# A change to a kernel

A Trainium2 kernel in raw Bass. Each change is traced through the code before it is run; then its result is given, and at the end why.

## The inputs

From the reference program:

~~~python
kernel_name = 'mk_decoder_preln_d1_seqx_r8_2b5367'
~~~

The reference program's inputs, by name, type and shape:

~~~text
x: float32 [16, 64, 512]
ctx_4096: float32 [16, 64, 512]
mask_1x1xSxS2_ff0: float32 [1, 1, 64, 64]
L0_xattn_Wq: float32 [4096, 512]
L0_xattn_Wk: float32 [1024, 512]
L0_xattn_Wv: float32 [1024, 512]
L0_xattn_Wo: float32 [512, 4096]
L0_xattn_q_norm_w: float32 [128]
L0_xattn_k_norm_w: float32 [128]
L0_ffn_gate_w: float32 [16, 512]
L0_ffn_bias: float32 [16]
L0_ffn_Wg: float32 [16, 256, 512]
L0_ffn_Wu: float32 [16, 256, 512]
L0_ffn_Wd: float32 [16, 512, 256]
L0_ffn_Sg: float32 [256, 512]
L0_ffn_Su: float32 [256, 512]
L0_ffn_Sd: float32 [512, 256]
~~~

## The kernel

This version passes the check below. Parts that the changes do not touch are left out, as marked.

~~~python
from contextlib import ExitStack
import concourse.bass as bass
# ... lines 3 to 8 stand in the diff
P = 128
B, S, D = 16, 64, 512
T = B * S
NT = T // P
KC = D // P
# ... lines 14 to 21 stand in the diff
HALF = D // 2
LG = 8
NJ = HALF // LG
# ... lines 25 to 31 stand in the diff
        def sem(name):
            return ctx.enter_context(nc.semaphore(name))
        ps = ctx.enter_context(nc.psum_tensor("ps", [P, 8, BANK], F32))
        ident = sb("ident", [P, P])
        swap = sb("swap", [P, P])
        blockmask = sb("blockmask", [P, 32])
        ones = sb("ones", [P, P], F16)
# ... lines 39 to 57 left out
        x_res = sb("x_res", [P, NT, D])
        ctx_hi = sb("ctx_hi", [P, KC, T], F16)
        ctx_lo = sb("ctx_lo", [P, KC, T], F16)
        hT_hi = sb("hT_hi", [P, KC, T], F16)
        hT_lo = sb("hT_lo", [P, KC, T], F16)
        reg_x = sb("reg_x", [P, 4096])
        reg_h = sb("reg_h", [P, 4096])
        reg_a = sb("reg_a", [P, 4096])
        reg_b = sb("reg_b", [P, 4096])
        reg_c = sb("reg_c", [P, 4096])
# ... lines 68 to 73 left out
        h_tok = reg_h[:, :].rearrange("p (t d) -> p t d", t=NT)
        def halves(region, n=2048):
# ... lines 76 to 82 left out
        wq_st = sb("wq_st", [P, KC, BANK])
        wq_hi = sb("wq_hi", [P, KC, BANK], F16)
        wq_lo = sb("wq_lo", [P, KC, BANK], F16)
        wkv_st = sb("wkv_st", [P, KC, 2 * HD])
        wkv_hi = sb("wkv_hi", [P, KC, 2 * HD], F16)
        wkv_lo = sb("wkv_lo", [P, KC, 2 * HD], F16)
        wo_st = sb("wo_st", [P, HG, D])
        wo_hi = sb("wo_hi", [P, HG, D], F16)
        wo_lo = sb("wo_lo", [P, HG, D], F16)
        sq32 = sb("sq32", [P, 2, BANK])
        k32 = sb("k32", [P, 2, BANK])
        ksq32 = sb("ksq32", [P, 2, BANK])
        ksq_hi = sb("ksq_hi", [P, 2, BANK], F16)
        ksq_lo = sb("ksq_lo", [P, 2, BANK], F16)
        rk = sb("rk", [P, 2, BANK])
        k_hi = sb("k_hi", [P, T], F16)
        k_lo = sb("k_lo", [P, T], F16)
        v_hi = sb("v_hi", [P, NT, HD], F16)
        v_lo = sb("v_lo", [P, NT, HD], F16)
        rq = sb("rq", [P, 32])
# ... lines 103 to 127 stand in the diff
        stats1, swapped, var_ready, lnvar_ready, rstd_ready = (
            sem("stats1"), sem("swapped"), sem("var_ready"), sem("lnvar_ready"), sem("rstd_ready"))
        h1_done, x_plus_h = sem("h1_done"), sem("x_plus_h")
        qT1_ps, qT1_done = sem("qT1_ps"), sem("qT1_done")
        gram, s1_shift, e1_done, p1_done = sem("gram"), sem("s1_shift"), sem("e1_done"), sem("p1_done")
        msg, x1_done, x1_moved = sem("msg"), sem("x1_done"), sem("x1_moved")
        h_done, hT_ps, hT_hi_done, hT_split = sem("h_done"), sem("hT_ps"), sem("hT_hi_done"), sem("hT_split")
# ... lines 135 to 140 left out
        q_hi_done, sq32_done, sq_hi_done, sq_split, q_split = (
# ... lines 142 to 151 left out
        ln_q, rq_done, ln_k, rk_done, o_added = (
            sem("ln_q"), sem("rq_done"), sem("ln_k"), sem("rk_done"), sem("o_added"))
        gate_hi_done, gate_split, logits, sig_exp, cw_done = (
            sem("gate_hi_done"), sem("gate_split"), sem("logits"), sem("sig_exp"), sem("cw_done"))
        wgu_hi_done, wgu_split, wd_hi_done, wd_split = (
            sem("wgu_hi_done"), sem("wgu_split"), sem("wd_hi_done"), sem("wd_split"))
# ... lines 158 to 163 stand in the diff
            xh_d = x_half.rearrange("p (n l) -> p n l", n=B)
            for j in range(4):
                sp.dma_start(xh[:, 4 * j:4 * j + 4, :], xh_d[:, 4 * j:4 * j + 4, :]).then_inc(x_in[j], 16)
            sp.dma_start(wq_st[:, :, :], wq[0]).then_inc(wq_in, 16)
            sp.dma_start(wkv_st[:, :, :], wkv[0]).then_inc(wkv_in, 16)
            sp.dma_start(wo_st[:, :, :], wo[0]).then_inc(wo_in, 16)
            x_pairs = xh.rearrange("p (t b) l -> p t b l", b=2)
            sp.wait_ge(x1_done, 8)
            for half in range(2):
                for b in range(2):
                    sp.dma_start(x_res[b * S:(b + 1) * S, :, half * HALF:(half + 1) * HALF],
                                 x_pairs[half * S:(half + 1) * S, :, b, :]).then_inc(x1_moved, 16)
            with sp.Fori(1, G) as g:
                sp.wait_ge(wq_split, g * KC)
                sp.dma_start(wq_st[:, :, :], wq[g]).then_inc(wq_in, 16)
                sp.wait_ge(wkv_split, g * 2)
                sp.dma_start(wkv_st[:, :, :], wkv[g]).then_inc(wkv_in, 16)
# ... lines 181 to 198 stand in the diff
            pool.memset(swap[:, :], 0.0).then_inc(zeroed, 1)
            pool.memset(blockmask[:, :], 0.0).then_inc(zeroed, 1)
            pool.memset(ones[:, :], 1.0).then_inc(consts, 1)
            pool.memset(eps_ln[:, :], EPS).then_inc(consts, 1)
            pool.memset(eps_q[:, :], 4096.0 * HD * EPS).then_inc(consts, 1)
            pool.wait_ge(zeroed, 3)
            pool.affine_select(out=ident[:, :], in_=ident[:, :], compare_op=ALU.not_equal, fill=1.0,
                               base=0, pattern=[[-1, P]], channel_multiplier=1).then_inc(consts, 1)
            pool.affine_select(out=swap[:, 0:64], in_=swap[:, 0:64], compare_op=ALU.not_equal, fill=1.0,
                               base=-64, pattern=[[-1, 64]], channel_multiplier=1).then_inc(consts, 1)
            pool.affine_select(out=swap[:, 64:128], in_=swap[:, 64:128], compare_op=ALU.not_equal, fill=1.0,
                               base=0, pattern=[[-1, 64]], channel_multiplier=1).then_inc(consts, 1)
            for q in range(4):
                rows = slice(32 * q, 32 * q + 32)
                pool.wait_ge(consts, 6 + 2 * q)
                pool.affine_select(out=blockmask[rows, 0:16], in_=blockmask[rows, 0:16], compare_op=ALU.is_ge,
                                   fill=NEG, base=15, pattern=[[0, 16]], channel_multiplier=-1).then_inc(consts, 1)
# ... lines 216 to 221 stand in the diff
                                   ALU.subtract).then_inc(ctx_split, 1)
            pool.wait_ge(h1_done, B)
            for j in range(4):
                n = slice(4 * j, 4 * j + 4)
# ... lines 226 to 258 left out
                    k_square_lo(i + 1, 1)
            iteration(-1, False, True, True)
            pool.wait_ge(mask_in, 32)
            with pool.Fori(0, G - 2) as i:
# ... lines 263 to 275 stand in the diff
            act.dma_start(ctx_st, ctx_t.rearrange("p (k t) -> p k t", k=KC)).then_inc(ctx_in, 16)
            act.dma_start(mask_sb[0:S, :], mask).then_inc(mask_in, 16)
            act.dma_start(mask_sb[S:P, :], mask).then_inc(mask_in, 16)
            act.dma_start(norm_sb[:, :], qk_norm).then_inc(small_in, 16)
            act.dma_start(gate_st[:, :, :], gate_t.rearrange("p (k e) -> p k e", k=KC)).then_inc(small_in, 16)
# ... lines 281 to 293 left out
            def wkv_chunk(c):
                act.activation(wkv_hi[:, 2 * c:2 * c + 2, :], wkv_st[:, 2 * c:2 * c + 2, :], ACT.Copy,
                               scale=WS).then_inc(wkv_hi_done, 1)
# ... lines 297 to 413 left out
            iteration(-1, False, True, True)
            with act.Fori(0, G - 2) as i:
                iteration(i, True, True, True)
            iteration(G - 2, True, True, False)
# ... lines 418 to 456 stand in the diff
            def then(ins):
# ... lines 458 to 463 stand in the diff
                    last = dve.bn_stats(bnst[:, n, :], xh[:, n, :])
                then(last)
            for n in range(B):
                last = dve.bn_aggr(mv[:, n, :], bnst[:, n, :])
            last.then_inc(stats1, 1)
# ... lines 469 to 639 left out
            with dve.Fori(0, G - 2) as i:
                iteration(i, True, True, True)
            iteration(G - 2, True, True, False)
            iteration(G - 1, True, False, False)
# ... lines 644 to 660 stand in the diff
            then(dve.tensor_tensor(score[:, :, :], score[:, :, :],
                                   bias_sb[:, :].unsqueeze(1).to_broadcast([P, NT, E]), ALU.add))
# ... lines 663 to 699 stand in the diff
                n = len(terms) * len(chunks)
                m = 0
                for c in chunks:
                    for lhsT, rhs in terms:
                        last = pe.matmul(dst, lhsT(c), rhs(c), start=(m == 0), stop=(m == n - 1))
                        m += 1
                return last
            def parts(lhs_hi, lhs_lo, rhs_hi, rhs_lo):
                return [(lhs_hi, rhs_hi), (lhs_hi, rhs_lo), (lhs_lo, rhs_hi)]
# ... lines 709 to 714 left out
            for jh in range(2):
                for half in range(2):
                    rows = slice(half * S, half * S + S)
# ... lines 718 to 886 left out
            with pe.Fori(1, G - 1) as i:
                iteration(i, True, True)
            iteration(G - 1, True, False)
            transpose_tokens(NT, 4)
            pe.wait_ge(gate_split, 1)
# ... lines 892 to 928 stand in the diff
    import numpy as np
    import concourse.bacc as bacc
    from concourse.bass_utils import run_bass_kernel_spmd
    def chunked(w):
# ... lines 933 to 938 left out
    gu = np.concatenate([np.concatenate([Wg, Sg[None]]), np.concatenate([Wu, Su[None]])], axis=1)
    down = np.concatenate([Wd, Sd[None]])
    arrays = {
# ... lines 942 to 948 left out
        "gate_t": chunked(np.asarray(L0_ffn_gate_w)).reshape(P, KC * E),
        "bias": np.broadcast_to(np.asarray(L0_ffn_bias), (P, E)),
        "wgu": chunked(gu),
        "wd": chunked(down),
    }
# ... lines 954 to 960 stand in the diff
~~~

## The check

Each version is built for the chip and then run in the instruction-level simulator with its race detector on. The run must end, and the outputs must be finite and agree with the reference within bounds. A version can fail by a data race, a semaphore race, a deadlock, NaN or inf, wrong values, a read of memory that it has not written, or a refusal by the build. The simulator fills memory that was never written with NaN and refuses most reads of bytes that still belong to an earlier tile.

## Change 1, to the kernel above

~~~diff
--- before.py
+++ after.py
@@ -3,6 +3,7 @@
 from concourse import mybir
 F32 = mybir.dt.float32
 F16 = mybir.dt.float16
+I32 = mybir.dt.int32
 ALU = mybir.AluOpType
 ACT = mybir.ActivationFunctionType
 AX = mybir.AxisListType
@@ -14,8 +15,17 @@
 H, G, HD = 32, 8, 128
 HG = H // G
 E, I = 16, 256
-NE = E + 1
+TOPK = 4
+SHARED = E
 IC = I // P
+SW = 112
+TS = 2 * SW
+TILES = (T * TOPK + E * (TS - 1)) // TS
+NS = 2 * TILES
+NTK = NT * TOPK
+NJT = -(-T // TS)
+HI8 = 8
+HROW = D + E
 EPS = 1e-5
 WS = 64.0
 NEG = -1e30
@@ -25,7 +35,7 @@
 BANK = 512
 def ev(i, per, j):
     return i * per + (j + 1)
-def decoder_kernel(nc, x_half, ctx_t, mask, wq, wkv, wo, qk_norm, gate_t, bias, wgu, wd, out):
+def decoder_kernel(nc, x_half, ctx_t, mask, wq, wkv, wo, qk_norm, gate_t, bias, wgu, wd, h_rows, out):
     with ExitStack() as ctx:
         def sb(name, shape, dt=F32):
             return ctx.enter_context(nc.sbuf_tensor(name, shape, dt))
@@ -103,25 +113,75 @@
         rowmax = sb("rowmax", [P, 4, 8])
         rowsum = sb("rowsum", [P, 4, 8])
         rowinv = sb("rowinv", [P, 4, 8])
-        wgu_st = reg_c[:, 0:2048].rearrange("p (k n) -> p k n", k=KC)
-        wd_st = reg_c[:, 2048:3072].rearrange("p (k n) -> p k n", k=IC)
-        wgu_hi, wgu_lo = wq_hi, wq_lo
-        wd_hi = wkv_hi[:, :, :].rearrange("p k n -> p (k n)").rearrange("p (k n) -> p k n", k=IC)
-        wd_lo = wkv_lo[:, :, :].rearrange("p k n -> p (k n)").rearrange("p (k n) -> p k n", k=IC)
+        def flat(buf):
+            return buf[:, :, :].rearrange("p k n -> p (k n)")
+        wgu_st = [reg[:, 0:2048].rearrange("p (k n) -> p k n", k=KC) for reg in (reg_c, reg_x)]
+        wd_st = [reg[:, 2048:3072].rearrange("p (k n) -> p k n", k=IC) for reg in (reg_c, reg_x)]
+        wgu_hi, wgu_lo = (wq_hi, wo_hi), (wq_lo, wo_lo)
+        wd_hi = [w.rearrange("p (k n) -> p k n", k=IC) for w in (flat(wkv_hi), reg_x[:, 3072:3584].bitcast(F16))]
+        wd_lo = [w.rearrange("p (k n) -> p k n", k=IC) for w in (flat(wkv_lo), reg_x[:, 3584:4096].bitcast(F16))]
         z_hi = reg_a[:, 0:1024].bitcast(F16).rearrange("p (c t) -> p c t", c=IC)
         z_lo = reg_a[:, 1024:2048].bitcast(F16).rearrange("p (c t) -> p c t", c=IC)
         silu = reg_a[:, 2048:3072].rearrange("p (u n) -> p u n", u=2)
         z32 = reg_a[:, 3072:4096].rearrange("p (u n) -> p u n", u=2)
+        on_b = reg_b[:, 0:NTK * SW // 2].bitcast(F16).rearrange("p (c s) -> p c s", s=SW)
+        on_a = reg_b[:, 2048:2048 + NTK * NS // 2].bitcast(F16).rearrange("p (c s) -> p c s", s=NS)
+        on_tok = flat(wq_st)[:, 0:NTK * NS // 2].bitcast(F16).rearrange("p (c s) -> p c s", s=NS)
+        def pair(region, col, n, dt=F32):
+            words = n if dt == F32 else n // 2
+            return [region[:, col + i * words:col + (i + 1) * words].bitcast(dt) if dt != F32 else
+                    region[:, col + i * words:col + (i + 1) * words] for i in range(2)]
+        tz_hi = [w.rearrange("p (c s) -> p c s", c=IC) for w in pair(reg_b, 0, IC * TS, F16)]
+        tz_lo = [w.rearrange("p (c s) -> p c s", c=IC) for w in pair(reg_b, IC * TS, IC * TS, F16)]
+        tsilu, tz32 = (w.rearrange("p (c s) -> p c s", c=IC) for w in pair(reg_b, 2 * IC * TS, IC * TS))
+        h_slot = [w.rearrange("p (h d) -> p h d", h=2) for w in pair(reg_b, 4 * IC * TS, 2 * HROW)]
+        tT_hi = [w.rearrange("p (k s) -> p k s", k=KC) for w in pair(flat(k32), 0, KC * TS, F16)]
+        tT_lo = [w.rearrange("p (k s) -> p k s", k=KC) for w in pair(flat(ksq32), 0, KC * TS, F16)]
+        y = [w.rearrange("p (h d) -> p h d", h=2) for w in pair(reg_h, 0, 2 * D)]
         score = sb("score", [P, NT, E])
         left = sb("left", [P, NT, E])
         top8 = sb("top8", [P, NT, 8])
-        sel = sb("sel", [P, NT, E])
+        sel = sb("sel", [P, NT, E], F16)
         wsum = sb("wsum", [P, NT])
-        cw = sb("cw", [P, NT, NE])
+        cw = sb("cw", [P, NT, E])
+        below = sb("below", [P, P], F16)
+        row_no = sb("row_no", [P, 1])
+        count_up = sb("count_up", [P, P])
+        tile_steps = sb("tile_steps", [P, NJT])
+        hi_steps = sb("hi_steps", [P, HI8])
+        lo_steps = sb("lo_steps", [P, HI8 - 1])
+        tok_no = sb("tok_no", [P, NT])
+        dump_no = sb("dump_no", [P, NS])
+        before = sb("before", [P, E, E])
+        offs = sb("offs", [P, NT + 1, E])
+        tiles = sb("tiles", [P, E])
+        first_tile = sb("first_tile", [P, E])
+        past_tile = sb("past_tile", [P, E])
+        eid = sb("eid", [P, TILES])
+        eid_int = sb("eid_int", [P, TILES], I32)
+        def carve(buf, *widths):
+            ends = [sum(widths[:i]) for i in range(len(widths) + 1)]
+            return [flat(buf)[:, i:j] for i, j in zip(ends, ends[1:])]
+        tile_cmp, steps_cmp, key, key8 = carve(sq32, TILES * E, NTK * HI8, NT * E, NT * 8)
+        tile_cmp = tile_cmp.rearrange("p (n e) -> p n e", e=E)
+        steps_cmp = steps_cmp.rearrange("p (c j) -> p c j", j=HI8)
+        key = key.rearrange("p (t e) -> p t e", e=E)
+        key8 = key8.rearrange("p (t k) -> p t k", k=8)
+        need, is_eid, slot, slot_hi, slot_lo, slot_rest, slot_a, slot_b, dump, row_f = carve(
+            rk, E * NJT, TILES * E, NTK, NTK, NTK, NTK, NTK, NTK, NS, NS)
+        need = need.rearrange("p (e j) -> p e j", j=NJT)
+        is_eid = is_eid.rearrange("p (n e) -> p n e", e=E)
+        from_row = sb("from_row", [P, NS], I32)
+        to_row = sb("to_row", [P, NS], I32)
+        from_now = sb("from_now", [P, 2, 2], I32)
+        to_now = sb("to_now", [P, 2, 2], I32)
+        cw_cmp = sb("cw_cmp", [P, 2, 2, E])
+        cw_slot = sb("cw_slot", [P, 2, 2])
         x_in = [sem(f"x_in{j}") for j in range(4)]
         ctx_in, mask_in, small_in = sem("ctx_in"), sem("mask_in"), sem("small_in")
         wq_in, wkv_in, wo_in = sem("wq_in"), sem("wkv_in"), sem("wo_in")
-        wgu_in, wd_in = sem("wgu_in"), sem("wd_in")
+        wgu_in = [sem(f"wgu_in{i}") for i in range(2)]
+        wd_in = [sem(f"wd_in{i}") for i in range(2)]
         zeroed, consts, dve_consts = sem("zeroed"), sem("consts"), sem("dve_consts")
         chain = sem("chain")
         ctx_hi_done, ctx_split = sem("ctx_hi_done"), sem("ctx_split")
@@ -158,6 +218,28 @@
         gu_ps, silu_done, z32_done, z_hi_done, z_split = (
             sem("gu_ps"), sem("silu_done"), sem("z32_done"), sem("z_hi_done"), sem("z_split"))
         d_ps, d_added, stored = sem("d_ps"), sem("d_added"), sem("stored")
+        numbers, tables, h_stored, cw_stored = sem("numbers"), sem("tables"), sem("h_stored"), sem("cw_stored")
+        sel_done, rank_ps, eid_done, onehots, slot_ps, rows_done = (
+            sem("sel_done"), sem("rank_ps"), sem("eid_done"), sem("onehots"), sem("slot_ps"), sem("rows_done"))
+        now, scattered = sem("now"), sem("scattered")
+        gathered = [sem(f"gathered{i}") for i in range(2)]
+        tT_ps, tT_hi_done, tT_split, cw_slot_done = sem("tT_ps"), sem("tT_hi_done"), sem("tT_split"), sem("cw_slot_done")
+        tgu_ps, tsilu_done, tz32_done, tz_hi_done, tz_split = (
+            sem("tgu_ps"), sem("tsilu_done"), sem("tz32_done"), sem("tz_hi_done"), sem("tz_split"))
+        cw_cmp_done = sem("cw_cmp_done")
+        td_ps, y_done = sem("td_ps"), sem("y_done")
+        def loaded(r, par):
+            return r * 8 + (8 if par else 16)
+        def slots_read(r, par):
+            return r * 16 + (16 if par else 0)
+        def rounds(eng, step):
+            for r in range(1, 5):
+                step(r, r % 2, r)
+            with eng.Fori(2, TILES // 2 - 1) as m:
+                step(2 * m + 1, 1, 5)
+                step(2 * m + 2, 0, 6)
+            for r in (TILES - 1, TILES):
+                step(r, r % 2, r)
         block = ctx.enter_context(nc.Block())
         @block.sync
         def _(sp):
@@ -181,18 +263,40 @@
                 sp.wait_ge(wo_split, g * HG)
                 sp.dma_start(wo_st[:, :, :], wo[g]).then_inc(wo_in, 16)
             sp.wait_ge(ssq_q_ps, G)
-            sp.dma_start(wgu_st, wgu[0]).then_inc(wgu_in, 16)
-            sp.dma_start(wd_st, wd[0]).then_inc(wd_in, 16)
-            with sp.Fori(1, NE) as e:
-                sp.wait_ge(wgu_split, e * KC)
-                sp.dma_start(wgu_st, wgu[e]).then_inc(wgu_in, 16)
-                sp.wait_ge(wd_split, e * IC)
-                sp.dma_start(wd_st, wd[e]).then_inc(wd_in, 16)
-            out_t = out.rearrange("(t p) d -> p t d", p=P)
+            sp.dma_start(wgu_st[0], wgu[SHARED]).then_inc(wgu_in[0], 16)
+            sp.dma_start(wd_st[0], wd[SHARED]).then_inc(wd_in[0], 16)
+            rows = h_rows.rearrange("(t p) d -> p t d", p=P)
+            sp.wait_ge(h_done, 2 * NT)
+            sp.dma_start(rows[:, :, 0:D], h_tok).then_inc(h_stored, 16)
+            sp.wait_ge(cw_done, 1)
+            sp.dma_start(rows[:, :, D:HROW], cw[:, :, :]).then_inc(h_stored, 16)
+            def load_expert(n, par):
+                e = sp.value_load(eid_int[0:1, bass.ds(n, 1)], min_val=0, max_val=E - 1)
+                return (wgu[bass.ds(e, 1), :, :, :].rearrange("o p k n -> p (o k) n"),
+                        wd[bass.ds(e, 1), :, :, :].rearrange("o p k n -> p (o k) n"))
+            sp.wait_ge(eid_done, 1)
+            for r in (1, 2):
+                gu_src, d_src = load_expert(r - 1, r % 2)
+                if r == 2:
+                    sp.wait_ge(wgu_split, KC * (r - 1))
+                sp.dma_start(wgu_st[r % 2], gu_src).then_inc(wgu_in[r % 2], 16)
+                if r == 2:
+                    sp.wait_ge(wd_split, IC * (r - 1))
+                sp.dma_start(wd_st[r % 2], d_src).then_inc(wd_in[r % 2], 16)
             for t in range(NT):
-                sp.wait_ge(d_added, ev(NE - 1, NT, t))
-                sp.dma_start(out_t[:, t, :], x_res[:, t, :]).then_inc(stored, 16)
-            sp.wait_ge(stored, 16 * NT)
+                sp.wait_ge(d_added, t + 1)
+                sp.dma_start(out[t * P:(t + 1) * P, :], x_res[:, t, :]).then_inc(stored, 16)
+            for i in range(2):
+                sp.dma_start(out[T + i * SW:T + (i + 1) * SW, :], x_res[0:SW, i, :]).then_inc(stored, 16)
+            with sp.Fori(1, TILES // 2) as m:
+                for par in (1, 0):
+                    r = 2 * m + (1 if par else 2)
+                    gu_src, d_src = load_expert(r - 1, par)
+                    sp.wait_ge(wgu_split, (r - 1) * KC)
+                    sp.dma_start(wgu_st[par], gu_src).then_inc(wgu_in[par], 16)
+                    sp.wait_ge(wd_split, (r - 1) * IC)
+                    sp.dma_start(wd_st[par], d_src).then_inc(wd_in[par], 16)
+            sp.wait_ge(scattered, 2 * 16 * TILES)
         @block.gpsimd
         def _(pool):
             pool.memset(ident[:, :], 0.0).then_inc(zeroed, 1)
@@ -216,6 +320,21 @@
                 pool.wait_ge(consts, 7 + 2 * q)
                 pool.affine_select(out=blockmask[rows, 16:32], in_=blockmask[rows, 16:32], compare_op=ALU.is_ge,
                                    fill=NEG, base=-16, pattern=[[0, 16]], channel_multiplier=1).then_inc(consts, 1)
+            pool.wait_ge(consts, 14)
+            iotas = [0]
+            def iota(buf, pattern, base, per_row):
+                if iotas[0]:
+                    pool.wait_ge(numbers, iotas[0])
+                iotas[0] += 1
+                pool.iota(buf, pattern=pattern, base=base, channel_multiplier=per_row,
+                          allow_small_or_imprecise_dtypes=True).then_inc(numbers, 1)
+            iota(count_up[:, :], [[1, P]], 0, 0)
+            iota(row_no[:, :], [[1, 1]], 0, 1)
+            iota(tile_steps[:, :], [[TS, NJT]], 0, 0)
+            iota(hi_steps[:, :], [[HI8 * SW, HI8]], HI8 * SW, 0)
+            iota(lo_steps[:, :], [[SW, HI8 - 1]], SW, 0)
+            iota(tok_no[:, :], [[P, NT]], -T, 1)
+            iota(dump_no[:, :], [[0, TILES], [SW, 2]], 0, 1)
             for c in range(KC):
                 pool.wait_ge(ctx_hi_done, c + 1)
                 pool.tensor_tensor(ctx_lo[:, c, :], ctx_st[:, c, :], ctx_hi[:, c, :],
@@ -263,13 +382,53 @@
                 iteration(i, True, True, True)
             iteration(G - 2, True, True, False)
             iteration(G - 1, True, False, False)
-            with pool.Fori(0, NE) as e:
-                for u in range(4):
-                    pool.wait_ge(z_hi_done, ev(e, 4, u))
-                    c, th = u % 2, u // 2
-                    cols = slice(th * BANK, th * BANK + BANK)
-                    pool.tensor_tensor(z_lo[:, c, cols], z32[:, u % 2, :], z_hi[:, c, cols],
-                                       ALU.subtract).then_inc(z_split, 1)
+            for u in range(4):
+                pool.wait_ge(z_hi_done, u + 1)
+                c, th = u % 2, u // 2
+                cols = slice(th * BANK, th * BANK + BANK)
+                pool.tensor_tensor(z_lo[:, c, cols], z32[:, u % 2, :], z_hi[:, c, cols],
+                                   ALU.subtract).then_inc(z_split, 1)
+            def gather(r, par, copies):
+                pool.tensor_copy(from_now[0:SW, par, :], from_row[0:SW, bass.ds((r - 1) * 2, 2)]).then_inc(now, 1)
+                pool.wait_ge(now, copies)
+                pool.nop(nofuse=True)
+                for h in range(2):
+                    pool.indirect_dma_start(h_slot[par][0:SW, h, :], None, h_rows, bass.IndirectOffsetOnAxis(
+                        ap=from_now[0:SW, par, h:h + 1], axis=0)).then_inc(gathered[par], 16)
+            def scatter(r, par, n, copies):
+                pool.wait_ge(y_done, 2 * r)
+                if n >= 2:
+                    pool.wait_ge(scattered, 32 * (r - 1))
+                pool.nop(nofuse=True)
+                pool.tensor_copy(to_now[0:SW, par, :], to_row[0:SW, bass.ds((r - 1) * 2, 2)]).then_inc(now, 1)
+                pool.wait_ge(now, copies)
+                if n == 1:
+                    pool.wait_ge(stored, 16 * (NT + 2))
+                pool.nop(nofuse=True)
+                for h in range(2):
+                    pool.indirect_dma_start(out, bass.IndirectOffsetOnAxis(ap=to_now[0:SW, par, h:h + 1], axis=0),
+                                            y[par][0:SW, h, :], None, compute_op=ALU.add).then_inc(scattered, 16)
+            def step(r, par, n):
+                ahead = r + 2
+                if n <= TILES - 2:
+                    pool.wait_ge(tT_ps, 2 * r)
+                    pool.nop(nofuse=True)
+                    gather(ahead, par, ahead + (r - 3 if n >= 3 else 0))
+                else:
+                    ahead = TILES
+                if n >= 3:
+                    scatter(r - 2, par, n - 2, ahead + r - 2)
+                for c in range(IC):
+                    pool.wait_ge(tz_hi_done, 2 * (r - 1) + c + 1)
+                    pool.tensor_tensor(tz_lo[par][:, c, :], tz32[:, c, :], tz_hi[par][:, c, :],
+                                       ALU.subtract).then_inc(tz_split, 1)
+            pool.wait_ge(rows_done, 1)
+            pool.wait_ge(h_stored, 32)
+            for r in (1, 2):
+                gather(r, r % 2, r)
+            rounds(pool, step)
+            for r in (TILES - 1, TILES):
+                scatter(r, r % 2, r, TILES + r)
         @block.scalar
         def _(act):
             act.preload_act_table_set("natural_log_exp_and_others")
@@ -418,39 +577,83 @@
             iteration(G - 1, True, False, False)
             ln_rstd(3, NT)
             transposed_hi(NT, 4)
-            def expert_weights_hi(e):
-                act.wait_ge(wgu_in, 16 * e + 16)
-                for c in range(KC):
-                    act.activation(wgu_hi[:, c, :], wgu_st[:, c, :], ACT.Copy, scale=WS).then_inc(wgu_hi_done, 1)
-            def down_weights_hi(e):
-                act.wait_ge(wd_in, 16 * e + 16)
-                for c in range(IC):
-                    act.activation(wd_hi[:, c, :], wd_st[:, c, :], ACT.Copy, scale=WS).then_inc(wd_hi_done, 1)
-            def gated(e, u):
-                act.wait_ge(gu_ps, ev(e, 4, u))
-                act.activation(silu[:, u % 2, :], ps[:, 2 * (u % 2), :], ACT.Silu, scale=1.0 / WS).then_inc(silu_done, 1)
-            def z_hi_part(e, u):
-                act.wait_ge(z32_done, ev(e, 4, u))
+            def expert_weights_hi(r, par, c):
+                if c == 0:
+                    act.wait_ge(wgu_in[par], loaded(r, par))
+                act.activation(wgu_hi[par][:, c, :], wgu_st[par][:, c, :], ACT.Copy, scale=WS).then_inc(wgu_hi_done, 1)
+            def down_weights_hi(r, par, c):
+                if c == 0:
+                    act.wait_ge(wd_in[par], loaded(r, par))
+                act.activation(wd_hi[par][:, c, :], wd_st[par][:, c, :], ACT.Copy, scale=WS).then_inc(wd_hi_done, 1)
+            act.wait_ge(q_split, 8 * G)
+            for c in range(KC):
+                expert_weights_hi(0, 0, c)
+            for c in range(IC):
+                down_weights_hi(0, 0, c)
+            act.wait_ge(logits, 1)
+            act.activation(score[:, :, :], ps[:, 7, 0:NT * E].rearrange("p (t e) -> p t e", e=E), ACT.Exp,
+                           scale=-1.0 / WS).then_inc(sig_exp, 1)
+            def z_hi_part(u):
+                act.wait_ge(z32_done, u + 1)
                 c, th = u % 2, u // 2
                 act.activation(z_hi[:, c, th * BANK:(th + 1) * BANK], z32[:, u % 2, :], ACT.Copy).then_inc(z_hi_done, 1)
-            def expert(e, more):
-                for u in range(4):
-                    gated(e, u)
-                    if u == 0:
-                        down_weights_hi(e)
-                    if u >= 1:
-                        z_hi_part(e, u - 1)
-                z_hi_part(e, 3)
+            for u in range(4):
+                act.wait_ge(gu_ps, u + 1)
+                if u >= 2:
+                    act.wait_ge(z32_done, u - 1)
+                act.activation(silu[:, u % 2, :], ps[:, 2 * (u % 3), :], ACT.Silu, scale=1.0 / WS).then_inc(silu_done, 1)
+                if u >= 1:
+                    z_hi_part(u - 1)
+            z_hi_part(3)
+            def slots_hi(r, par):
+                for j in range(2):
+                    act.wait_ge(tT_ps, 2 * (r - 1) + j + 1)
+                    act.activation(tT_hi[par][:, 2 * j:2 * j + 2, :],
+                                   ps[:, 4 + j, 0:2 * TS].rearrange("p (k s) -> p k s", k=2),
+                                   ACT.Copy).then_inc(tT_hi_done, 1)
+            def gated(r, c):
+                act.wait_ge(tgu_ps, 2 * (r - 1) + c + 1)
+                act.activation(tsilu[:, c, :], ps[:, c, 0:TS], ACT.Silu, scale=1.0 / WS).then_inc(tsilu_done, 1)
+            def gated_hi(r, par, c):
+                act.wait_ge(tz32_done, 2 * (r - 1) + c + 1)
+                act.activation(tz_hi[par][:, c, :], tz32[:, c, :], ACT.Copy).then_inc(tz_hi_done, 1)
+            def weighted(r, par, n, h):
+                act.wait_ge(td_ps, 2 * (r - 1) + h + 1)
+                if h == 0:
+                    act.wait_ge(cw_slot_done, r)
+                    if n >= 3:
+                        act.wait_ge(scattered, 32 * (r - 2))
+                act.activation(y[par][0:SW, h, :], ps[0:SW, 6 + h, :], ACT.Copy,
+                               scale=cw_slot[0:SW, par, h:h + 1]).then_inc(y_done, 1)
+            def step(r, par, n):
+                more = n < TILES
                 if more:
-                    expert_weights_hi(e + 1)
-            act.wait_ge(q_split, 8 * G)
-            expert_weights_hi(0)
-            act.wait_ge(logits, 1)
-            act.activation(score[:, :, :], ps[:, 0, 0:NT * E].rearrange("p (t e) -> p t e", e=E), ACT.Exp,
-                           scale=-1.0 / WS).then_inc(sig_exp, 1)
-            with act.Fori(0, NE - 1) as e:
-                expert(e, True)
-            expert(NE - 1, False)
+                    slots_hi(r + 1, 1 - par)
+                    if n == 1:
+                        act.wait_ge(gu_ps, 4)
+                    else:
+                        act.wait_ge(tgu_ps, 2 * (r - 1))
+                    expert_weights_hi(r + 1, 1 - par, 0)
+                    expert_weights_hi(r + 1, 1 - par, 1)
+                gated(r, 0)
+                if more:
+                    expert_weights_hi(r + 1, 1 - par, 2)
+                gated_hi(r, par, 0)
+                if more:
+                    expert_weights_hi(r + 1, 1 - par, 3)
+                gated(r, 1)
+                down_weights_hi(r, par, 0)
+                gated_hi(r, par, 1)
+                down_weights_hi(r, par, 1)
+                if n >= 2:
+                    for h in range(2):
+                        weighted(r - 1, 1 - par, n - 1, h)
+            for c in range(KC):
+                expert_weights_hi(1, 1, c)
+            slots_hi(1, 1)
+            rounds(act, step)
+            for h in range(2):
+                weighted(TILES, TILES % 2, TILES, h)
         @block.vector
         def _(dve):
             steps = [0]
@@ -458,6 +661,11 @@
                 steps[0] += 1
                 ins.then_inc(chain, 1)
                 dve.wait_ge(chain, steps[0])
+            dve.wait_ge(numbers, 7)
+            dve.tensor_scalar(below[:, :], count_up[:, :], row_no[:, 0:1], None, ALU.is_gt)
+            dve.tensor_tensor(before[:, :, :], count_up[:, 0:E].unsqueeze(1).to_broadcast([P, E, E]),
+                              count_up[:, 0:E].unsqueeze(2).to_broadcast([P, E, E]), ALU.is_lt)
+            then(dve.memset(offs[:, 0, :], 0.0))
             for j in range(4):
                 dve.wait_ge(x_in[j], 16)
                 for n in range(4 * j, 4 * j + 4):
@@ -644,17 +852,22 @@
             dve.wait_ge(o_added, NT * G)
             layer_norm(3)
             transposed_lo(NT, 4)
-            def gu_lo(e):
-                for c in range(KC):
-                    dve.wait_ge(wgu_hi_done, ev(e, KC, c))
-                    dve.scalar_tensor_tensor(wgu_lo[:, c, :], wgu_st[:, c, :], WS, wgu_hi[:, c, :],
-                                             ALU.mult, ALU.subtract).then_inc(wgu_split, 1)
-            def d_lo(e):
-                for c in range(IC):
-                    dve.wait_ge(wd_hi_done, ev(e, IC, c))
-                    dve.scalar_tensor_tensor(wd_lo[:, c, :], wd_st[:, c, :], WS, wd_hi[:, c, :],
-                                             ALU.mult, ALU.subtract).then_inc(wd_split, 1)
-            gu_lo(0)
+            def expert_weights_lo(r, par, c):
+                dve.wait_ge(wgu_hi_done, KC * r + c + 1)
+                dve.scalar_tensor_tensor(wgu_lo[par][:, c, :], wgu_st[par][:, c, :], WS, wgu_hi[par][:, c, :],
+                                         ALU.mult, ALU.subtract).then_inc(wgu_split, 1)
+            def down_weights_lo(r, par, c):
+                dve.wait_ge(wd_hi_done, IC * r + c + 1)
+                dve.scalar_tensor_tensor(wd_lo[par][:, c, :], wd_st[par][:, c, :], WS, wd_hi[par][:, c, :],
+                                         ALU.mult, ALU.subtract).then_inc(wd_split, 1)
+            def shared_z(u):
+                dve.wait_ge(silu_done, u + 1)
+                if u >= 2:
+                    dve.wait_ge(z_split, u - 1)
+                dve.scalar_tensor_tensor(z32[:, u % 2, :], ps[:, 2 * (u % 3) + 1, :], 1.0 / WS, silu[:, u % 2, :],
+                                         ALU.mult, ALU.mult).then_inc(z32_done, 1)
+            for c in range(KC):
+                expert_weights_lo(0, 0, c)
             dve.wait_ge(sig_exp, 1)
             then(dve.tensor_scalar(score[:, :, :], score[:, :, :], 1.0, None, ALU.add))
             then(dve.reciprocal(score[:, :, :], score[:, :, :]))
@@ -663,37 +876,128 @@
             for t in range(NT):
                 last = dve.max(top8[:, t, :], score[:, t, :])
             then(last)
-            then(dve.tensor_reduce(wsum[:, :], top8[:, :, 0:4], AX.X, ALU.add))
-            then(dve.memset(top8[:, :, 4:8], -NEG))
+            then(dve.tensor_reduce(wsum[:, :], top8[:, :, 0:TOPK], AX.X, ALU.add))
+            then(dve.memset(top8[:, :, TOPK:8], -NEG))
             for t in range(NT):
                 last = dve.match_replace(left[:, t, :], top8[:, t, :], score[:, t, :], NEG)
             then(last)
-            then(dve.tensor_tensor(sel[:, :, :], left[:, :, :], score[:, :, :], ALU.not_equal))
-            then(dve.tensor_tensor(sel[:, :, :], sel[:, :, :], score[:, :, :], ALU.mult))
-            then(dve.tensor_scalar(wsum[:, :], wsum[:, :], 1e-20, WS, ALU.add, ALU.mult))
+            dve.tensor_tensor(sel[:, :, :], left[:, :, :], score[:, :, :], ALU.not_equal).then_inc(sel_done, 1)
+            dve.tensor_scalar(wsum[:, :], wsum[:, :], 1e-20, WS, ALU.add, ALU.mult).then_inc(sel_done, 1)
+            for c in range(IC):
+                down_weights_lo(0, 0, c)
+            dve.wait_ge(sel_done, 2)
+            dve.tensor_tensor(cw[:, :, :], sel[:, :, :], score[:, :, :], ALU.mult)
             then(dve.reciprocal(wsum[:, :], wsum[:, :]))
-            then(dve.tensor_tensor(cw[:, :, 0:E], sel[:, :, :], wsum[:, :].unsqueeze(2).to_broadcast([P, NT, E]), ALU.mult))
-            then(dve.memset(cw[:, :, E:NE], 1.0 / WS))
-            def expert(e, more):
-                for u in range(4):
-                    dve.wait_ge(silu_done, ev(e, 4, u))
-                    if u >= 2:
-                        dve.wait_ge(z_split, ev(e, 4, u - 2))
-                    dve.scalar_tensor_tensor(z32[:, u % 2, :], ps[:, 2 * (u % 2) + 1, :], 1.0 / WS, silu[:, u % 2, :],
-                                             ALU.mult, ALU.mult).then_inc(z32_done, 1)
-                    if u == 0:
-                        d_lo(e)
-                for t in range(NT):
-                    dve.wait_ge(d_ps, ev(e, NT, t))
-                    dve.scalar_tensor_tensor(x_res[:, t, :], ps[:, 4 + t % 4, :], cw[:, t, bass.ds(e, 1)],
-                                             x_res[:, t, :], ALU.mult, ALU.add).then_inc(d_added, 1)
-                    if more and t < KC:
-                        dve.wait_ge(wgu_hi_done, ev(e + 1, KC, t))
-                        dve.scalar_tensor_tensor(wgu_lo[:, t, :], wgu_st[:, t, :], WS, wgu_hi[:, t, :],
-                                                 ALU.mult, ALU.subtract).then_inc(wgu_split, 1)
-            with dve.Fori(0, NE - 1) as e:
-                expert(e, True)
-            expert(NE - 1, False)
+            dve.tensor_tensor(cw[:, :, :], cw[:, :, :], wsum[:, :].unsqueeze(2).to_broadcast([P, NT, E]),
+                              ALU.mult).then_inc(cw_done, 1)
+            shared_z(0)
+            dve.wait_ge(rank_ps, 1)
+            rank = ps[:, 6, 0:NT * E].rearrange("p (t e) -> p t e", e=E)
+            total = ps[:, 6, NT * E:2 * NT * E].rearrange("p (t e) -> p t e", e=E)
+            for t in range(NT):
+                then(dve.tensor_tensor(offs[:, t + 1, :], offs[:, t, :], total[:, t, :], ALU.add))
+            then(dve.tensor_tensor(need[:, :, :], offs[:, NT, :].unsqueeze(2).to_broadcast([P, E, NJT]),
+                                   tile_steps[:, :].unsqueeze(1).to_broadcast([P, E, NJT]), ALU.is_gt))
+            then(dve.tensor_reduce(tiles[:, :], need[:, :, :], AX.X, ALU.add))
+            then(dve.tensor_tensor(before[:, :, :], before[:, :, :],
+                                   tiles[:, :].unsqueeze(1).to_broadcast([P, E, E]), ALU.mult))
+            then(dve.tensor_reduce(first_tile[:, :], before[:, :, :], AX.X, ALU.add))
+            then(dve.tensor_tensor(past_tile[:, :], first_tile[:, :], tiles[:, :], ALU.add))
+            then(dve.tensor_tensor(tile_cmp[:, :, :], past_tile[:, :].unsqueeze(1).to_broadcast([P, TILES, E]),
+                                   count_up[:, 0:TILES].unsqueeze(2).to_broadcast([P, TILES, E]), ALU.is_le))
+            then(dve.tensor_reduce(eid[:, :], tile_cmp[:, :, :], AX.X, ALU.add))
+            then(dve.tensor_scalar(eid[:, :], eid[:, :], float(E - 1), None, ALU.min))
+            dve.tensor_copy(eid_int[:, :], eid[:, :]).then_inc(eid_done, 1)
+            shared_z(1)
+            then(dve.tensor_scalar(first_tile[:, :], first_tile[:, :], float(TS), 1.0, ALU.mult, ALU.add))
+            then(dve.tensor_tensor(key[:, :, :], offs[:, 0:NT, :],
+                                   first_tile[:, :].unsqueeze(1).to_broadcast([P, NT, E]), ALU.add))
+            then(dve.tensor_tensor(key[:, :, :], key[:, :, :], rank, ALU.add))
+            then(dve.tensor_tensor(key[:, :, :], key[:, :, :], sel[:, :, :], ALU.mult))
+            for t in range(NT):
+                last = dve.max(key8[:, t, :], key[:, t, :])
+            then(last)
+            then(dve.tensor_scalar(slot[:, :].rearrange("p (t k) -> p t k", k=TOPK), key8[:, :, 0:TOPK], -1.0, None,
+                                   ALU.add))
+            hi_cmp, lo_cmp = steps_cmp[:, :, :], steps_cmp[:, :, 0:HI8 - 1]
+            then(dve.tensor_tensor(hi_cmp, slot[:, :].unsqueeze(2).to_broadcast([P, NTK, HI8]),
+                                   hi_steps[:, :].unsqueeze(1).to_broadcast([P, NTK, HI8]), ALU.is_ge))
+            then(dve.tensor_reduce(slot_hi[:, :], hi_cmp, AX.X, ALU.add))
+            then(dve.scalar_tensor_tensor(slot_rest[:, :], slot_hi[:, :], -float(HI8 * SW), slot[:, :],
+                                          ALU.mult, ALU.add))
+            then(dve.tensor_tensor(lo_cmp, slot_rest[:, :].unsqueeze(2).to_broadcast([P, NTK, HI8 - 1]),
+                                   lo_steps[:, :].unsqueeze(1).to_broadcast([P, NTK, HI8 - 1]), ALU.is_ge))
+            then(dve.tensor_reduce(slot_lo[:, :], lo_cmp, AX.X, ALU.add))
+            dve.scalar_tensor_tensor(slot_a[:, :], slot_hi[:, :], float(HI8), slot_lo[:, :], ALU.mult, ALU.add)
+            then(dve.scalar_tensor_tensor(slot_b[:, :], slot_lo[:, :], -float(SW), slot_rest[:, :], ALU.mult, ALU.add))
+            shared_z(2)
+            dve.tensor_tensor(on_a, slot_a[:, :].unsqueeze(2).to_broadcast([P, NTK, NS]),
+                              count_up[:, 0:NS].unsqueeze(1).to_broadcast([P, NTK, NS]), ALU.is_equal)
+            then(dve.tensor_tensor(on_b, slot_b[:, :].unsqueeze(2).to_broadcast([P, NTK, SW]),
+                                   count_up[:, 0:SW].unsqueeze(1).to_broadcast([P, NTK, SW]), ALU.is_equal))
+            shared_z(3)
+            for t in range(NT):
+                ks = slice(t * TOPK, (t + 1) * TOPK)
+                last = dve.tensor_scalar(on_tok[:, ks, :], on_a[:, ks, :], tok_no[:, t:t + 1], None, ALU.mult)
+            last.then_inc(onehots, 1)
+            def shared_add(t):
+                dve.wait_ge(d_ps, t + 1)
+                dve.scalar_tensor_tensor(x_res[:, t, :], ps[:, t % 4, :], 1.0 / WS, x_res[:, t, :],
+                                         ALU.mult, ALU.add).then_inc(d_added, 1)
+            for t in range(4):
+                shared_add(t)
+            dve.wait_ge(slot_ps, 1)
+            then(dve.scalar_tensor_tensor(dump[0:SW, :], ps[0:SW, 7, 0:NS], 0.0, dump_no[0:SW, :],
+                                          ALU.is_equal, ALU.mult))
+            then(dve.scalar_tensor_tensor(row_f[0:SW, :], ps[0:SW, 7, 0:NS], float(T), dump[0:SW, :],
+                                          ALU.add, ALU.add))
+            dve.tensor_copy(to_row[0:SW, :], row_f[0:SW, :])
+            dve.tensor_scalar(from_row[0:SW, :], row_f[0:SW, :], float(T - 1), None, ALU.min).then_inc(rows_done, 1)
+            for c in range(KC):
+                expert_weights_lo(1, 1, c)
+            for t in range(4, NT):
+                shared_add(t)
+            then(dve.tensor_tensor(is_eid[:, :, :], eid[:, :].unsqueeze(2).to_broadcast([P, TILES, E]),
+                                   count_up[:, 0:E].unsqueeze(1).to_broadcast([P, TILES, E]), ALU.is_equal))
+            def slots_lo(r, par):
+                for j in range(2):
+                    dve.wait_ge(tT_hi_done, 2 * (r - 1) + j + 1)
+                    dve.tensor_tensor(tT_lo[par][:, 2 * j:2 * j + 2, :],
+                                      ps[:, 4 + j, 0:2 * TS].rearrange("p (k s) -> p k s", k=2),
+                                      tT_hi[par][:, 2 * j:2 * j + 2, :], ALU.subtract).then_inc(tT_split, 1)
+            def gated_up(r, n, c):
+                dve.wait_ge(tsilu_done, 2 * (r - 1) + c + 1)
+                if n >= 2:
+                    dve.wait_ge(tz_split, 2 * (r - 2) + c + 1)
+                dve.scalar_tensor_tensor(tz32[:, c, :], ps[:, c, 256:256 + TS], 1.0 / WS, tsilu[:, c, :],
+                                         ALU.mult, ALU.mult).then_inc(tz32_done, 1)
+            def slot_weights(r, par, n):
+                if n >= 3:
+                    dve.wait_ge(y_done, 2 * (r - 2))
+                dve.wait_ge(gathered[par], slots_read(r, par))
+                dve.tensor_tensor(cw_cmp[0:SW, par, :, :], h_slot[par][0:SW, :, D:HROW],
+                                  is_eid[0:SW, bass.ds(r - 1, 1), :].to_broadcast([SW, 2, E]),
+                                  ALU.mult).then_inc(cw_cmp_done, 1)
+                dve.wait_ge(cw_cmp_done, r)
+                dve.tensor_reduce(cw_slot[0:SW, par, :], cw_cmp[0:SW, par, :, :], AX.X, ALU.add).then_inc(cw_slot_done, 1)
+            def step(r, par, n):
+                more = n < TILES
+                if more:
+                    slots_lo(r + 1, 1 - par)
+                    expert_weights_lo(r + 1, 1 - par, 0)
+                    expert_weights_lo(r + 1, 1 - par, 1)
+                gated_up(r, n, 0)
+                if more:
+                    expert_weights_lo(r + 1, 1 - par, 2)
+                    expert_weights_lo(r + 1, 1 - par, 3)
+                gated_up(r, n, 1)
+                for c in range(IC):
+                    down_weights_lo(r, par, c)
+                if more:
+                    slot_weights(r + 1, 1 - par, n + 1)
+            slots_lo(1, 1)
+            slot_weights(1, 1, 1)
+            rounds(dve, step)
         @block.tensor
         def _(pe):
             def product(dst, terms, chunks):
@@ -892,37 +1196,96 @@
             pe.wait_ge(hT_split, 2 * NT)
             for t in range(NT):
                 rows = slice(t * P, (t + 1) * P)
-                last = product(ps[:, 0, t * E:(t + 1) * E],
+                last = product(ps[:, 7, t * E:(t + 1) * E],
                                parts(lambda c: hT_hi[:, c, rows], lambda c: hT_lo[:, c, rows],
                                      lambda c: gate_hi[:, c, :], lambda c: gate_lo[:, c, :]), range(KC))
             last.then_inc(logits, 1)
-            pe.wait_ge(sig_exp, 1)
-            def expert(e, first):
-                pe.wait_ge(wgu_split, e * KC + KC)
-                for u in range(4):
-                    c, th = u % 2, u // 2
-                    cols = slice(th * BANK, (th + 1) * BANK)
-                    if not (first and u < 2):
-                        pe.wait_ge(z32_done, 4 * e + (u - 1))
+            def shared_unit(u):
+                if u == 0:
+                    pe.wait_ge(wgu_split, KC)
+                if u == 3:
+                    pe.wait_ge(z32_done, 1)
+                c, th = u % 2, u // 2
+                cols = slice(th * BANK, (th + 1) * BANK)
+                for gu in range(2):
+                    w = slice(gu * I + c * P, gu * I + (c + 1) * P)
+                    last = product(ps[:, 2 * (u % 3) + gu, :],
+                                   parts(lambda k: wgu_hi[0][:, k, w], lambda k: wgu_lo[0][:, k, w],
+                                         lambda k: hT_hi[:, k, cols], lambda k: hT_lo[:, k, cols]), range(KC))
+                last.then_inc(gu_ps, 1)
+            def shared_down(t):
+                if t % 4 == 0:
+                    pe.wait_ge(z_split, 2 + t // 2)
+                if t == 0:
+                    pe.wait_ge(wd_split, IC)
+                    pe.wait_ge(z32_done, 4)
+                if t >= 4:
+                    pe.wait_ge(d_added, t - 3)
+                rows = slice(t * P, (t + 1) * P)
+                product(ps[:, t % 4, :],
+                        parts(lambda c: z_hi[:, c, rows], lambda c: z_lo[:, c, rows],
+                              lambda c: wd_hi[0][:, c, :], lambda c: wd_lo[0][:, c, :]), range(IC)).then_inc(d_ps, 1)
+            shared_unit(0)
+            pe.wait_ge(sel_done, 1)
+            chosen = sel[:, :, :].rearrange("p t e -> p (t e)")
+            pe.matmul(ps[:, 6, 0:NT * E], below[:, :], chosen, start=True, stop=True)
+            pe.matmul(ps[:, 6, NT * E:2 * NT * E], ones[:, :], chosen, start=True, stop=True).then_inc(rank_ps, 1)
+            for u in range(1, 4):
+                shared_unit(u)
+            for t in range(4):
+                shared_down(t)
+            pe.wait_ge(onehots, 1)
+            for k in range(NTK):
+                last = pe.matmul(ps[0:SW, 7, 0:NS], on_b[:, k, :], on_tok[:, k, :], start=(k == 0), stop=(k == NTK - 1))
+            last.then_inc(slot_ps, 1)
+            for t in range(4, NT):
+                shared_down(t)
+            def transpose_slots(r, par, n):
+                pe.wait_ge(gathered[par], slots_read(r, par))
+                if n >= 2:
+                    pe.wait_ge(tT_split, 2 * (r - 1))
+                for j in range(2):
+                    for k in range(2):
+                        for h in range(2):
+                            c = 2 * j + k
+                            col = k * TS + h * SW
+                            last = pe.transpose(ps[:, 4 + j, col:col + SW], h_slot[par][0:SW, h, c * P:(c + 1) * P],
+                                                ident[0:SW, 0:SW])
+                    last.then_inc(tT_ps, 1)
+            def gate_up(r, par, n):
+                pe.wait_ge(tT_split, 2 * r)
+                pe.wait_ge(wgu_split, KC * r + KC)
+                for c in range(IC):
+                    if n >= 2:
+                        pe.wait_ge(tz32_done, 2 * (r - 2) + c + 1)
                     for gu in range(2):
                         w = slice(gu * I + c * P, gu * I + (c + 1) * P)
-                        last = product(ps[:, 2 * (u % 2) + gu, :],
-                                       parts(lambda k: wgu_hi[:, k, w], lambda k: wgu_lo[:, k, w],
-                                             lambda k: hT_hi[:, k, cols], lambda k: hT_lo[:, k, cols]), range(KC))
-                    last.then_inc(gu_ps, 1)
-                pe.wait_ge(wd_split, e * IC + IC)
-                for t in range(NT):
-                    if t % 4 == 0:
-                        pe.wait_ge(z_split, 4 * e + 2 + t // 2)
-                    if not (first and t < 4):
-                        pe.wait_ge(d_added, NT * e + (t - 3))
-                    rows = slice(t * P, (t + 1) * P)
-                    product(ps[:, 4 + t % 4, :],
-                            parts(lambda c: z_hi[:, c, rows], lambda c: z_lo[:, c, rows],
-                                  lambda c: wd_hi[:, c, :], lambda c: wd_lo[:, c, :]), range(IC)).then_inc(d_ps, 1)
-            expert(0, True)
-            with pe.Fori(1, NE) as e:
-                expert(e, False)
+                        last = product(ps[:, c, 256 * gu:256 * gu + TS],
+                                       parts(lambda k: wgu_hi[par][:, k, w], lambda k: wgu_lo[par][:, k, w],
+                                             lambda k: tT_hi[par][:, k, :], lambda k: tT_lo[par][:, k, :]), range(KC))
+                    last.then_inc(tgu_ps, 1)
+            def down(r, par, n):
+                pe.wait_ge(wd_split, IC * r + IC)
+                pe.wait_ge(tz_split, 2 * r)
+                for h in range(2):
+                    if n >= 2:
+                        pe.wait_ge(y_done, 2 * (r - 2) + h + 1)
+                    rows = slice(h * SW, (h + 1) * SW)
+                    product(ps[0:SW, 6 + h, :],
+                            parts(lambda c: tz_hi[par][:, c, rows], lambda c: tz_lo[par][:, c, rows],
+                                  lambda c: wd_hi[par][:, c, :], lambda c: wd_lo[par][:, c, :]),
+                            range(IC)).then_inc(td_ps, 1)
+            def step(r, par, n):
+                if n < TILES:
+                    transpose_slots(r + 1, 1 - par, n + 1)
+                if n == 1:
+                    pe.wait_ge(d_added, NT)
+                gate_up(r, par, n)
+                if n >= 2:
+                    down(r - 1, 1 - par, n - 1)
+            transpose_slots(1, 1, 1)
+            rounds(pe, step)
+            down(TILES, TILES % 2, TILES)
 def kernel(x, ctx_4096, mask_1x1xSxS2_ff0, L0_xattn_Wq, L0_xattn_Wk, L0_xattn_Wv, L0_xattn_Wo,
            L0_xattn_q_norm_w, L0_xattn_k_norm_w, L0_ffn_gate_w, L0_ffn_bias, L0_ffn_Wg, L0_ffn_Wu,
            L0_ffn_Wd, L0_ffn_Sg, L0_ffn_Su, L0_ffn_Sd):
@@ -954,7 +1317,8 @@
     nc = bacc.Bacc("TRN2", target_bir_lowering=False, num_devices=1)
     arrays = {f"in_{k}": np.ascontiguousarray(v) for k, v in arrays.items()}
     args = [nc.dram_tensor(k, v.shape, F32, kind="ExternalInput").ap() for k, v in arrays.items()]
-    out = nc.dram_tensor("out_x", (T, D), F32, kind="ExternalOutput").ap()
-    decoder_kernel(nc, *args, out)
+    h_rows = nc.dram_tensor("h_rows", (T, HROW), F32).ap()
+    out = nc.dram_tensor("out_x", (T + TS, D), F32, kind="ExternalOutput").ap()
+    decoder_kernel(nc, *args, h_rows, out)
     r = run_bass_kernel_spmd(nc, [arrays], core_ids=[0])
-    return r.results[0]["out_x"].reshape(B, S, D)
+    return r.results[0]["out_x"][0:T].reshape(B, S, D)
~~~

### Trace

1. The diff, in order.
   - Constants: TILES = 7664 // 224 = 34, NS = 68, NTK = 32, NJT = 5, HROW = 528. A DRAM tensor `h_rows` is added.
   - Buffers: expert weights become two-deep. `on_a`, `on_b`, `tz_*` and `h_slot` go in `reg_b`, `y` in `reg_h`, `tT_*` in `k32`/`ksq32`. Scratch is carved from `sq32` and `rk`.
   - Semaphores: `wgu_in`, `wd_in` and `gathered` become pairs. The helpers `loaded`, `slots_read` and `rounds` are added.
   - sync: stores h and cw, loads weights by `eid_int`, stores `out`.
   - gpsimd: seven iotas, the shared z_lo, then gather/scatter rounds.
   - scalar, vector, tensor: the shared expert, routing, and 34 tile rounds. Logits and slots use bank 7, rank bank 6, transposes 4/5, gate/up 0/1, down 6/7.

2. Do the carved spaces fit? `reg_b`: `tz_hi` 0..448, `tz_lo` 448..896, `tsilu`/`tz32` 896..1792, `h_slot` 1792..2848 and 2848..3904, within 4096. `on_b` takes 1792 words and `on_a` 2048..3136. `sq32`: 544+256+128+64 = 992. `rk`: 80+544+192+136 = 952. `tT_hi`: 2*448 = 896 of 1024. All fit. The whole SBUF total cannot be formed, since some allocations are left out. New named buffers add about 4 KiB.

3. Constants start-up: `pool.wait_ge(consts, 14)`. Increments are 3 memsets, 3 selects and 8 block-mask selects = 14. Seven iotas then give `numbers` 7, which DVE awaits. No cycle exists here.

4. Routing arithmetic. `below[k,m]` is m > k, so rank counts earlier rows. `before` sums tiles of smaller experts. `need` with steps 0..896 gives ceil(count/224) up to 5. The largest slot is 7615; 7615 // 896 = 8, matching eight `hi_steps`; the rest is at most 895, matching seven `lo_steps`. `slot_a` stays at or below 67. Token numbers minus 1024 lie in -1024..-1, exact in fp16. Empty slots map to rows 1024 + 112*h + p, at most 1247, inside the 1248 rows of `out`. Values are sound.

5. Shared-expert banks. Unit u uses banks 2*(u%3) and the next: 0/1, 2/3, 4/5, 0/1. Unit 3 waits `z32_done` 1, which follows the silu read. `shared_down(0)` waits `z32_done` 4, and t >= 4 waits `d_added` t-3. Bank 7 is reused for slots after `onehots`, which DVE gives after `sig_exp`. Bank 6 is next written by `down(1)`, after `wd_split` 4, later on DVE than its rank reads. Banks are ordered.

6. Could the new early waits deadlock? SP needs `cw_done`, then `eid_done`. DVE reaches `eid_done` after `shared_z(0)` and `rank_ps`. PE gives `rank_ps` after unit 0 and `sel_done` 1. ACT supplies silu 0 after `gu_ps` 1. Every link is available.

7. Weight-load counts. `loaded`: r=0→16, r=2→32, r=1→16, r=3→32. The SP loop m=1..16 covers r=3..34. Load r waits `wgu_split` (r-1)*4, so r-2 is split. ACT overwrites `wgu_hi[1-par]` after `tgu_ps` 2*(r-1), i.e. gate_up(r-1) is done. `wd_hi[par]` at r follows weighted(r-2), which waited on `td_ps`.

8. `rounds`: r = 1..4, then m=2..15 gives 5..32, then 33, 34. Pool `now`: gathers 1 and 2 give 1, 2; steps 1 and 2 want 3, 4; step 3 wants 5 then 6; step 32 wants 63 then 64; step 33 wants 34+31 = 65; step 34 wants 66; the tail wants 67 and 68. The counts agree.

9. Scatter side: `y[par]` is rewritten after `scattered` 32*(r-2), and each scatter waits for the earlier one's 32*(r-1). The first waits `stored` 160 = 16*(8+2). Tokens within one tile are distinct and dump rows differ by h. The Trainium skill's DMA page requires unique scatter indices and a semaphore wait between accumulates on the same bytes; both hold.

10. Who reads `h_slot[par]` before gather(r+2) refills it? There are two readers. PE reads columns 0..511 in `transpose_slots`. DVE reads columns 512..527 in `slot_weights`: `h_slot[par][0:SW, :, D:HROW]`. Pool's guard is only `pool.wait_ge(tT_ps, 2 * r)`, then `gather(ahead, par, ...)`, which writes `h_slot[par][0:SW, h, :]`, all 528 columns.

11. Does `tT_ps` imply the DVE read? At r=1, PE waits `gathered[1]` 32, transposes, and makes `tT_ps` 2. Pool then copies the indices for tile 3, waits on its own `now` 3 and issues the DMA into `h_slot[1]`. DVE first does `slots_lo(1, 1)`, which needs `tT_hi_done` 2 from ACT, itself after `tT_ps`. Only then does it run `slot_weights(1, 1, 1)`. The read therefore comes later on DVE than the event Pool waited for, and no edge leads from it to Pool's gather.

12. Does another wait close it in later rounds? At r=5, Pool has passed `tz_hi_done` 8 in step 4, hence `tz32_done` 8, which is DVE `gated_up(4, n, 1)`. In DVE's step 4, `slot_weights(5, ...)` stands after `gated_up` and after both `down_weights_lo`. Pool's `scatter(3)` comes after the gather of 7, and its `y_done` 6 concerns tile 3. `cw_cmp_done` is awaited by DVE alone, and `cw_slot_done` by ACT alone. At r=32, the last gather (34), the gap is the same. The read and the DMA write are unordered throughout.

13. Remaining reuse: `tz32[c]` waits `tz_split`; `tsilu[c]` follows `tz32_done`; `tT_hi[1-par]` follows `tgu_ps` 2*(r-1) from `gated(r-1, 1)`; `cw_slot[par]` waits `y_done` 2*(r-2). These close. `from_now` is safe, because `tT_ps` follows the gather's completion.

14. Weighing. The one fault found is the write-after-read on `h_slot[par]` columns 512..527, DVE against the gather DMA, present from round 1. The gather's latency may often let the read win, so values might come out right, but the missing edge does not depend on timing. A race detector should report it at the gather for tile 3. The forecast is a data race.

Verdict before the run: it fails with a data race (chance of passing: 8 in 100).

### Result

The version failed with a data race.

~~~text
RaceCondition: Single-core race (core 0)
READ(reg_b) without proper synchronization with prior op WRITE(reg_b) that updates gathered1 to 48, but this READ only waited on gathered1 >= 32. The prior op is SDMA packets on SWDGE queue 0 (qPoolDynamic) engines 0,1,2,3,4,5,6,7,8,9,10,11,12,13,14,15 (#4 on engine 0).
Prior Instruction I-485 :  PL DMACopy out=[dt.float32@reg_b_set+2848:[[4096, 112], [1, 528]]] in=[dt.float32@h_rows_set:[[528, 1024], [1, 528]], dt.int32@from_now_set+2:[[4, 112], [1, 1]], R[Pool_last_index_483]] queue=qPoolDynamic mode=Copy oob_is_err=True cce_op=AluOpType.bypass single_packet=False ant_dge_precooked=False  update:S[gathered1]+=16
Current Instruction I-2528 : DVE TensorTensor wait:S[gathered1]>=32 out=[dt.float32@cw_cmp_set+32:[[64, 112], [1, 32]]] in=[dt.float32@reg_b_set+3360:[[4096, 112], [528, 2], [1, 16]], dt.float32@rk_set+80:[[1024, 112], [0, 2], [1, 16]]] op=AluOpType.mult  update:S[cw_cmp_done]++1
~~~

## Trying a fix

Steps 10 to 12 found this. The DVE read of `reg_b` at 3360 is columns 512..527 of `h_slot[1]`; the write at 2848 is tile 3's first gather, taking `gathered1` to 48, past the awaited 32. Pool must also await `cw_cmp_done` at `r`, signalled by that read.

~~~diff
--- before.py
+++ after.py
@@ -413,4 +413,5 @@
                 if n <= TILES - 2:
                     pool.wait_ge(tT_ps, 2 * r)
+                    pool.wait_ge(cw_cmp_done, r)
                     pool.nop(nofuse=True)
                     gather(ahead, par, ahead + (r - 3 if n >= 3 else 0))
~~~

Both readers of `h_slot[par]` now finish before the refill, in straight rounds and in the loop. The new risk is a deadlock: `slot_weights(r)` runs in DVE's step r-1 and needs gather r and `y_done` 2*(r-2), which rest on Pool's step r-2 or earlier, so no cycle forms. `cw_cmp_done` rises once per tile, each rise ordered by DVE's own wait. A fault hidden behind the first, or in left-out lines, remains possible. Chance of passing: 86 in 100.

The patched version passed the check.

The run confirms that the added wait removes the reported race without a deadlock; the patched version was not run on a chip. It cures the fault at the gather. What it gives up is the overlap of gather r+2 with DVE's work before its read for tile r. The forecast's "runs in DVE's step r-1" is false for r = 1, where `slot_weights(1, 1, 1)` stands before `rounds(dve, step)`.

## Why change 1 failed

The rule comes from the code and the message: a buffer may be refilled only when the refill is ordered after every read of its old contents. Before the change there was no gathered buffer; DVE took its weights from `cw`, written once.

The fault could give wrong values on a chip. The Trainium skill's DMA page has the issuing sequencer do any semaphore wait before dispatch, and none covered this reader. A late read would take tile 3's weights; how often is not known.

The trace in hindsight. The forecast before the run was right. Steps 10 to 12 decided it, and they hold. Step 14 named the right pair, but was wrong to expect the report at the gather for tile 3: the detector raised it at the DVE read, its current instruction, and named that gather as the prior one. The patched version's pass on the simulator supports steps 4, 6, 8 and 9 on values, progress and counts. Step 2 left the SBUF total open because allocations were left out; the build settles it, since the failing version reached the simulator.

To carry over. When a DMA refills a double buffer, list every engine that reads any column of it and check that the refill is ordered after each one's last read of the old contents. A wait on the PE transposes does not cover a later DVE read of the extra columns.
